# A change to a kernel

A Trainium2 kernel in raw Bass. Each change is traced through the code before it is run; then its result is given, and at the end why.

## The inputs

The reference program's inputs, by name, type and shape:

~~~text
L0_attn_x: float32 [8, 256, 128]
L0_attn_wq: float32 [128, 128]
L0_attn_bq: float32 [128]
L0_attn_wk: float32 [32, 128]
L0_attn_bk: float32 [32]
L0_attn_wv: float32 [32, 128]
L0_attn_bv: float32 [32]
L0_attn_wo: float32 [128, 128]
L0_attn_bo: float32 [128]
L0_ffn_gate_w: float32 [128, 8]
L0_ffn_gate_up_w: float32 [8, 128, 512]
L0_ffn_down_w: float32 [8, 256, 128]
L1_attn_Wq: float32 [128, 128]
L1_attn_bq: float32 [128]
L1_attn_Wk: float32 [128, 128]
L1_attn_bk: float32 [128]
L1_attn_Wv: float32 [128, 128]
L1_attn_bv: float32 [128]
L1_attn_Wo: float32 [128, 128]
L1_ffn_w_gate: float32 [352, 128]
L1_ffn_w_up: float32 [352, 128]
L1_ffn_w_down: float32 [128, 352]
~~~

## The kernel

This version passes the check below. Parts that the changes do not touch are left out, as marked.

~~~python
from contextlib import ExitStack
import numpy as np
import concourse.bass as bass
from concourse import mybir
F32 = mybir.dt.float32
F16 = mybir.dt.float16
BF16 = mybir.dt.bfloat16
U16 = mybir.dt.uint16
U32 = mybir.dt.uint32
ALU = mybir.AluOpType
ACT = mybir.ActivationFunctionType
AX_X = mybir.AxisListType.X
P = 128
ROWS = 8
TOK = 256
QT = TOK // P
D = 128
H, HD = 16, 8
KV0 = 4
GRP = 4
SLOTS = H // GRP
E, FF = 8, 256
FC = FF // P
NF = 352
NCH = [(0, 128), (128, 128), (256, 96)]
BLK = 16
EPS = 1e-5
W_UP = 64.0
M_ONE = 1024.0
# ... lines 30 to 126 stand in the diff
class Plan:
    def __init__(self, steps):
        self.at = {}
        self.count = {}
        for kind, takes in UNITS.items():
            n = 0
            for step in steps:
# ... lines 134 to 141 left out
class Section:
    def __init__(self, steps, row, before, turns):
        self.steps, self.row = steps, row
        self.plan = Plan(steps)
        self.base = {}
        for kind in UNITS:
            self.base[kind] = before[kind] // 2 + (turns * (self.plan.count[kind] // 2))
    def unit(self, kind, step, n=0):
        k = self.plan.at[kind, step] + n
        return k % 2, self.base[kind] + (k // 2 + 1)
def sections(eng):
    before = {k: 0 for k in UNITS}
    def past(section, times=1):
        for k in UNITS:
            before[k] += times * section.plan.count[k]
    s = Section(FRONT_STEPS, -1, before, 0)
    yield s
    past(s)
# ... lines 160 to 169 stand in the diff
    yield Section(TAIL, ROWS, before, 0)
class Chain:
    def __init__(self, eng, sem, in_loop):
        self.eng, self.sem, self.in_loop = eng, sem, in_loop
        self.base, self.k = 0, 0
    def section(self, steps, turn):
# ... lines 176 to 183 stand in the diff
            self.base, self.k = self.moved, 0
    def __call__(self, ins):
        self.k += 1
        ins.then_inc(self.sem, 1)
        self.eng.wait_ge(self.sem, self.base + self.k)
DVE_LOOP = 64
POOL_LOOP = 0
def two_layers(nc, a, out):
    with ExitStack() as ctx:
# ... lines 193 to 196 left out
        def sem(name):
            return ctx.enter_context(nc.semaphore(name))
        def dram(name, shape, dt):
            return nc.dram_tensor(name, shape, dt, kind="Internal").ap()
        ring = [ps(f"ring{n}", [P, 2, QT, TOK]) for n in range(2)]
        side = [ps(f"side{n}", [P, 512]) for n in range(2)]
        pvb = ps("pvb", [P, 2, TOK])
        acc = ps("acc", [P, 512])
        ident = sb("ident", [P, P])
# ... lines 206 to 210 left out
        wo = [sb(f"wo{l}", [P, D]) for l in range(2)]
# ... lines 212 to 217 left out
        wgu = sb("wgu", [P, E * 2 * FF])
        wgu16 = sb("wgu16", [P, 2, E * 2 * FF], F16)
        wdn = sb("wdn", [P, E * FC, D])
        fraw = sb("fraw", [P, 3, 2, D])
        draw = sb("draw", [P, NF])
        fqt = sb("fqt", [P, 6, D])
        dq = sb("dq", [P, NF])
        wgT, wuT = sb("wgT", [P, NF]), sb("wuT", [P, NF])
        wdT = sb("wdT", [P, 3, D])
        half = sb("half", [P, QT])
        unused = sb("unused", [P, 4])
        xin, xres, x1, xkeep, xout = (sb(n, [P, QT, D]) for n in ("xin", "xres", "x1", "xkeep", "xout"))
# ... lines 230 to 257 left out
        sgf, hf = sb("sgf", [P, QT, NF]), sb("hf", [P, QT, NF])
        hq = sb("hq", [P, QT, NF])
        hqT = sb("hqT", [P, QT, 3, P])
        xq, xqT = sb("xq", [P, QT, D]), sb("xqT", [P, TOK])
        fam, frs = sb("fam", [P, 32]), sb("frs", [P, 32])
        fv = sb("fv", [P, NF])
        f16 = [sb(f"f16_{n}", [P, NF], BF16) for n in range(4)]
        q_d = [dram(f"q_d{l}", (H, 3, HD, TOK), F16) for l in range(2)]
        k_d = [dram(f"k_d{l}", ([KV0, H][l], 3, HD, TOK), F16) for l in range(2)]
        m_d = [dram(f"m_d{l}", (2, H * QT, P), F16) for l in range(2)]
        p_d = dram("p_d", (E * QT, P), F32)
        side_full, side_read = [sem("side_full0"), sem("side_full1")], [sem("side_read0"), sem("side_read1")]
        ring_full, ring_read = [sem("ring_full0"), sem("ring_full1")], [sem("ring_read0"), sem("ring_read1")]
# ... lines 271 to 281 stand in the diff
        rstd_set = [sem(f"rstd_set{l}") for l in range(2)]
        xn_set = [sem(f"xn_set{l}") for l in range(2)]
        xT16_set = sem("xT16_set")
        hi_set = [sem(f"hi_set{l}") for l in range(2)]
        lo_set = sem("lo_set")
        qk_stored = [sem(f"qk_stored{l}") for l in range(2)]
        qk_stacked = [sem(f"qk_stacked{l}") for l in range(2)]
        rope_set = sem("rope_set")
        mhi_set = [sem(f"mhi_set{l}") for l in range(2)]
        m_stored = [sem(f"m_stored{l}") for l in range(2)]
        m_stacked = [sem(f"m_stacked{l}") for l in range(2)]
        gap_set, gap_exp, pw_set = sem("gap_set"), sem("gap_exp"), sem("pw_set")
        p_stored, p_spread = sem("p_stored"), sem("p_spread")
        sg_set, sgp_set, down_done = sem("sg_set"), sem("sgp_set"), sem("down_done")
        hq_set, xq_set = sem("hq_set"), sem("xq_set")
        out_stored = sem("out_stored")
        dve_step, pool_step = sem("dve_step"), sem("pool_step")
        x_v = a["x"].rearrange("b (q p) d -> b p q d", p=P)
        out_v = out.rearrange("b (q p) d -> b p q d", p=P)
        block = ctx.enter_context(nc.Block())
        loads = [
            (ident[:], a["ident"]), (cols[:], a["cols"]), (gate_w[:], a["gate_w"]), (iota8[:], a["iota8"]),
            (wq[0][:], a["wq0"]), (wk[0][:], a["wk0"]), (wv[0][:], a["wv0"]),
            (wgu[:], a["wgu"].rearrange("e d f -> d e f")), (bo[:], a["bo"].partition_broadcast(P)),
            (wdn[:], a["wdn"].rearrange("e (c p) d -> p (e c) d", p=P)),
            (fraw[:, 0:2, 0, :], a["w_gate"][0:256, :].rearrange("(c p) d -> p c d", p=P)),
            (fraw[0:96, 2, 0, :], a["w_gate"][256:NF, :]),
            (fraw[:, 0:2, 1, :], a["w_up"][0:256, :].rearrange("(c p) d -> p c d", p=P)),
            (fraw[0:96, 2, 1, :], a["w_up"][256:NF, :]), (draw[:], a["w_down"]),
            (wo[0][:], a["wo0"]), (wq[1][:], a["wq1"]), (wqs[:], a["wqs"]), (wk[1][:], a["wk1"]),
# ... lines 312 to 329 stand in the diff
                    q_src = q_d[l].rearrange("(s r) t d n -> r (t d) s n", r=GRP)[r]
                    if l == 0:
                        k_src = k_d[0].rearrange("s t d n -> (t d) s n")
                    else:
# ... lines 334 to 339 stand in the diff
                sp.dma_start(m_d[l].rearrange("c p n -> p c n"), m16[l][:]).then_inc(m_stored[l], 16)
                sp.wait_ge(m_stored[l], 16 * b + 16)
                src = m_d[l].rearrange("c (s r q) n -> r c s (q n)", r=GRP, q=QT)
                for r in range(GRP):
                    sp.dma_start(qst[l][32 * r + 24:32 * r + 26, :, :], src[r]).then_inc(m_stacked[l], 16)
            for sec in sections(sp):
                i = sec.row
                for step in sec.steps:
# ... lines 348 to 354 stand in the diff
                        sp.dma_start(p_d, pT[:]).then_inc(p_stored, 16)
                        sp.wait_ge(p_stored, 16 * (i + 1) + 16)
# ... lines 357 to 371 stand in the diff
                sp.wait_ge(qk_stored[l], 96 * ROWS)
                sp.wait_ge(m_stored[l], 16 * ROWS)
# ... lines 374 to 389 stand in the diff
                h, v = full
                pe.wait_ge(side_read[h], v - 1)
                return side[h], side_full[h]
            def x_turned(sec, step, src, b):
                bank, full = claim(sec.unit("side", step))
                for q in range(QT):
                    last = pe.transpose(bank[:, q * P:(q + 1) * P], src[:, q, :], ident[:])
                last.then_inc(full, 1)
            def scores(sec, l, n, b):
# ... lines 399 to 408 left out
                last.then_inc(ring_full[h], 1)
            def turned_scores(sec, l, n, b):
# ... lines 411 to 420 left out
                last.then_inc(ring_full[h], 1)
            def pv(sec, l, s, b, evacs):
# ... lines 423 to 428 left out
                for kt in range(QT):
                    for r in range(GRP):
                        w = vaug[0][:, kt, s, :] if l == 0 else vaug[1][:, kt, GRP * s + r, :]
                        last = pe.matmul(pvb[32 * r:32 * r + 32, s % 2, :], w, ex[:, h, r, kt, :],
                                         start=(kt == 0), stop=(kt == QT - 1))
                last.then_inc(group_done[h], 1)
            for sec in sections(pe):
# ... lines 436 to 442 stand in the diff
                        x_turned(sec, step, xn[l], b)
                    elif name == "rt":
                        h, v = sec.unit("side", ("xt", 0, 0))
                        pe.wait_ge(side_read[h], v)
                        bank, full = claim(sec.unit("side", step))
                        for q in range(QT):
                            last = pe.matmul(bank[:, q * E:(q + 1) * E], xnT[0][:, q * P:(q + 1) * P], gate_w[:],
                                             start=True, stop=True)
                        last.then_inc(full, 1)
                    elif name == "v":
                        w = wv[l].shape[1]
                        bank, full = claim(sec.unit("side", step))
                        for q in range(QT):
                            last = pe.matmul(bank[:, q * w:(q + 1) * w], xnT[l][:, q * P:(q + 1) * P], wv[l][:],
                                             start=True, stop=True)
                        last.then_inc(full, 1)
# ... lines 459 to 481 left out
                    elif name == "m":
# ... lines 483 to 485 left out
                        bank, full = claim(sec.unit("side", step))
                        pe.transpose(bank[0:H * QT, 0:P], nm[l][:].rearrange("p h q -> p (h q)"),
                                     ident[:]).then_inc(full, 1)
                    elif name == "st":
                        turned_scores(sec, l, n, b)
                    elif name == "pv":
                        lone = sec.steps is TAIL or sec.steps is FIRST
                        if sec.steps is FIRST:
                            before = 0
                        elif l == 0:
                            before = 2 + 4 * (i - 1)
                        else:
                            before = 4 + 4 * (i - 1) if sec.steps is not TAIL else 2 * (2 * ROWS - 1)
# ... lines 499 to 505 stand in the diff
                            at = e * 2 * FF + j * FF + f * P
                            o = bank[:, j * TOK:(j + 1) * TOK]
                            pe.matmul(o, wgu16[:, 0, at:at + P], xT16[:, 0, :], start=True, stop=False)
# ... lines 509 to 519 stand in the diff
                        last.then_inc(down_done, 1)
                    elif name == "fg":
                        for j, w in enumerate((wgT, wuT)):
                            bank, full = claim(sec.unit("side", step, j))
                            pe.matmul(bank[:, 0:NF], xqT[:, n * P:(n + 1) * P], w[:],
                                      start=True, stop=True).then_inc(full, 1)
                    elif name == "hqt":
                        pe.wait_ge(hq_set, 2 * (i - 1) + n + 1)
                        bank, full = claim(sec.unit("side", step))
                        for c, (lo, w) in enumerate(NCH):
                            last = pe.transpose(bank[0:w, c * P:(c + 1) * P], hq[:, n, lo:lo + w], ident[:])
                        last.then_inc(full, 1)
# ... lines 532 to 544 left out
                    elif name == "at":
                        for q in range(QT):
                            h, v = sec.unit("side", ("ot", l, q))
                            pe.wait_ge(side_read[h], v)
                        x_turned(sec, step, attn[l], b)
                    elif name == "wo":
                        if l == 1:
                            pe.wait_ge(acc_read, 2 * i if sec.steps is not TAIL else 2 * ROWS - 1)
                            if sec.steps is not TAIL:
                                pe.wait_ge(acc_read, 2 * i)
                            for q in range(QT):
                                h, v = sec.unit("side", ("hqt", 1, q))
                                pe.wait_ge(side_read[h], v)
                                for c, (lo, w) in enumerate(NCH):
                                    last = pe.matmul(acc[:, q * D:(q + 1) * D], hqT[0:w, q, c, :], wdT[0:w, c, :],
                                                     start=(q == 0 and c == 0), stop=False, skip_group_check=True)
                        h, v = sec.unit("side", ("at", l, 0))
                        pe.wait_ge(side_read[h], v)
                        for q in range(QT):
# ... lines 564 to 584 stand in the diff
                return side[h], side_read[h]
            for sec in sections(act):
                i = sec.row
                for step in sec.steps:
                    name, l, n = step
                    b = i - l
                    if name == "xt" and l == 0:
                        bank, read = filled(sec.unit("side", step))
                        act.wait_ge(xT16_set, i + 1)
                        act.activation(xT16[:, 0, :], bank[:, 0:TOK], ACT.Copy)
                        act.activation(xnT[0][:], bank[:, 0:TOK], ACT.Copy).then_inc(read, 1)
                    elif name == "xt":
                        bank, read = filled(sec.unit("side", step))
                        act.activation(xnT[1][:], bank[:, 0:TOK], ACT.Copy).then_inc(read, 1)
                    elif name == "qk":
                        bank, _ = filled(sec.unit("side", step))
                        act.wait_ge(qk_stored[0], 96 * (i + 1))
                        act.activation(qk16[0][:, 0, :], bank[:, 0:TOK], ACT.Identity, bias=bq[0])
                        act.activation(qk16[0][0:KV0 * HD, 2, :], bank[0:KV0 * HD, TOK:2 * TOK], ACT.Identity,
                                       bias=bk[0]).then_inc(hi_set[0], 1)
                    elif name == "rope":
# ... lines 606 to 612 stand in the diff
                        bank, read = filled(sec.unit("side", step))
                        act.wait_ge(p_stored, 16 * (i + 1))
                        act.activation(pT[:], bank[0:E * QT, 0:P], ACT.Copy).then_inc(read, 1)
                    elif name == "m":
                        bank, _ = filled(sec.unit("side", step))
                        act.activation(m16[l][:, 0, :], bank[0:H * QT, 0:P], ACT.Copy,
                                       scale=1.0 / M_ONE).then_inc(mhi_set[l], 1)
                    elif name == "st":
                        h, v = sec.unit("ring", step)
                        g, gv = sec.unit("group", ("pv", l, n // 2))
                        act.wait_ge(ring_full[h], v)
# ... lines 624 to 628 left out
                    elif name == "ev":
                        for s in (2 * n, 2 * n + 1):
                            g, gv = sec.unit("group", ("pv", l, s))
                            act.wait_ge(group_done[g], gv)
                        act.activation(osb[l][:, 2 * n:2 * n + 2, :], pvb[:], ACT.Copy).then_inc(pv_read, 1)
                    elif name == "at":
                        bank, read = filled(sec.unit("side", step))
# ... lines 636 to 643 stand in the diff
                        bank, read = filled(sec.unit("side", step, 0))
                        act.activation(sgf[:, n, :], bank[:, 0:NF], ACT.Silu).then_inc(read, 1)
                    elif name == "hqt":
                        bank, read = filled(sec.unit("side", step))
                        act.wait_ge(acc_read, 2 * i - 1)
                        act.activation(hqT[:, n, 0:2, :], bank[:, 0:2 * P].rearrange("p (c t) -> p c t", c=2),
                                       ACT.Copy)
                        act.activation(hqT[0:96, n, 2, :], bank[0:96, 2 * P:3 * P], ACT.Copy).then_inc(read, 1)
                    elif name == "xqt":
                        bank, read = filled(sec.unit("side", step))
                        act.activation(xqT[:], bank[:, 0:TOK], ACT.Copy).then_inc(read, 1)
        @block.gpsimd
        def _(pool):
            link = Chain(pool, pool_step, POOL_LOOP)
            link(pool.memset(half[:], -0.5))
            pool.memset(kst[0][:], M_ONE)
            pool.memset(kst[1][:], M_ONE)
            for l in range(2):
# ... lines 662 to 668 stand in the diff
                for step in sec.steps:
                    name, l, n = step
                    if name == "ln":
                        b = i + 1 if l == 0 else i
                        pool.wait_ge(stats_set[l], b + 1)
                        pool.tensor_tensor(rstd[l][:], veps[l][:], half[:], ALU.pow).then_inc(rstd_set[l], 1)
                    elif name == "xt" and l == 0:
                        h, v = sec.unit("side", step)
                        pool.wait_ge(side_read[h], v)
# ... lines 678 to 698 stand in the diff
                        for j in range(2):
                            h, v = sec.unit("side", ("q", 1, j))
                            pool.wait_ge(side_read[h], v)
                        pool.tensor_tensor(rot[:], rt1[:], rt2[:], ALU.add).then_inc(rope_set, 1)
                        pool.wait_ge(hi_set[1], i + 1)
                        pool.wait_ge(rope_set, i + 1)
                        pool.tensor_tensor(qk16[1][:, 1:4:2, :], rot[:], qk16[1][:, 0:4:2, :],
                                           ALU.subtract).then_inc(lo_set, 1)
        @block.vector
        def _(dve):
            link = Chain(dve, dve_step, DVE_LOOP)
            def quantize(dst, src, w, parts=P, done=None):
                nb = w // BLK
                def blocks(t):
                    return t.rearrange("p (n k) -> p n k", k=BLK)
                def flat(t):
                    return t[0:parts, 0:w]
                am, rs = fam[0:parts, 0:nb], frs[0:parts, 0:nb]
                link(dve.tensor_reduce(am, blocks(src), AX_X, ALU.max, apply_absolute_value=True))
                link(dve.tensor_scalar(am, am, 1.0 / 6.0, 1e-12, ALU.mult, ALU.max))
                link(dve.reciprocal(rs, am))
                link(dve.scalar_tensor_tensor(blocks(flat(fv)), blocks(src), PRED,
                                              rs[:, :, None].broadcast_to([parts, nb, BLK]), ALU.mult, ALU.mult))
                v, d, m, c = (flat(t) for t in f16)
                upper = flat(fv).bitcast(U16).rearrange("p (n t) -> p n t", t=2)[:, :, 1]
                link(dve.tensor_scalar(v.bitcast(U16), upper, 1, None, ALU.bitwise_or))
                link(dve.tensor_scalar(m, v, 2.0, -2.0, ALU.min, ALU.max))
                link(dve.tensor_scalar(m, m, 1.5 * 2.0 ** 22, -1.5 * 2.0 ** 22, ALU.add, ALU.add))
                link(dve.tensor_scalar(d.bitcast(U16), v.bitcast(U16), 0x20, None, ALU.add))
                link(dve.tensor_scalar(d.bitcast(U16), d.bitcast(U16), 0xFFC0, None, ALU.bitwise_and))
                link(dve.tensor_scalar(c, d, 2.0, -2.0, ALU.min, ALU.max))
                link(dve.tensor_tensor(d, d, c, ALU.subtract))
                link(dve.tensor_tensor(m, m, d, ALU.add))
                last = dve.tensor_tensor(blocks(dst), blocks(m), am[:, :, None].broadcast_to([parts, nb, BLK]),
                                         ALU.mult)
                if done is None:
                    link(last)
# ... lines 736 to 751 stand in the diff
                return side[h], side_read[h]
            def settle():
                dve.memset(unused[:, 0:1], 0.0)
            def layernorm(l, src, b):
                for q in range(QT):
                    link(dve.bn_stats(stats[:, q, :], src[:, q, :]))
# ... lines 758 to 762 left out
                for q in range(QT):
                    last = dve.tensor_scalar(xn[l][:, q, :], src[:, q, :], mv[l][:, q, 0:1], rstd[l][:, q:q + 1],
                                             ALU.subtract, ALU.mult)
                last.then_inc(xn_set[l], 1)
            def route():
# ... lines 768 to 773 left out
                dve.tensor_tensor(rw[:, 0, :], mx[:, :, 1], mx[:, :, 0], ALU.subtract).then_inc(gap_set, 1)
            def weigh(b):
                dve.wait_ge(gap_exp, b + 1)
                link(dve.tensor_scalar(rw[:, 2, :], rw[:, 1, :], 1.0, W_UP, ALU.add, ALU.mult))
                link(dve.reciprocal(rw[:, 3, :], rw[:, 2, :]))
                link(dve.tensor_tensor(rw[:, 4, :], rw[:, 3, :], rw[:, 1, :], ALU.mult))
                for q in range(QT):
                    link(dve.tensor_scalar(pa[:], iota8[:], mif[:, q, 0:1], rw[:, 3, q:q + 1],
                                           ALU.is_equal, ALU.mult))
                    link(dve.tensor_scalar(pw[:, :, q], iota8[:], mif[:, q, 1:2], rw[:, 4, q:q + 1],
                                           ALU.is_equal, ALU.mult))
                    last = dve.tensor_tensor(pw[:, :, q], pw[:, :, q], pa[:], ALU.add)
                    if q < QT - 1:
                        link(last)
                last.then_inc(pw_set, 1)
            for sec in sections(dve):
                i = sec.row
# ... lines 791 to 797 stand in the diff
                            layernorm(0, xin, i + 1)
                        else:
                            dve.wait_ge(acc_full, 1 if sec.steps is FIRST else 2 * i)
                            if sec.steps is not FIRST:
                                dve.wait_ge(xkeep_set, i)
                            last = dve.tensor_tensor(x1[:], acc[:, 0:TOK].rearrange("p (q d) -> p q d", q=QT),
                                                     xres[:], ALU.add)
                            last.then_inc(acc_read, 1)
                            dve.wait_ge(acc_read, 1 if sec.steps is FIRST else 2 * i)
                            layernorm(1, x1, i)
                    elif name == "rt":
                        bank, read = filled(sec.unit("side", step))
                        h, v = sec.unit("side", step)
# ... lines 811 to 818 stand in the diff
                        dve.tensor_copy(vaug[l][:, :, :, 0:HD],
# ... lines 820 to 826 stand in the diff
                        t = qk16[0]
                        link(dve.scalar_tensor_tensor(t[:, 1, :], bank[:, 0:TOK], bq[0], t[:, 0, :],
                                                      ALU.add, ALU.subtract))
                        dve.scalar_tensor_tensor(t[0:kh, 3, :], bank[0:kh, TOK:2 * TOK], bk[0], t[0:kh, 2, :],
                                                 ALU.add, ALU.subtract).then_inc(read, 1)
                    elif name == "q":
                        bank, read = filled(sec.unit("side", step))
# ... lines 834 to 837 left out
                        dve.scalar_tensor_tensor(rt2[:, n, :], bank[:, TOK:2 * TOK], bias_s, ropes[:],
                                                 ALU.add, ALU.mult).then_inc(read, 1)
# ... lines 840 to 843 left out
                    elif name == "s":
                        h, v = sec.unit("ring", step)
                        dve.wait_ge(ring_full[h], v)
                        dve.tensor_reduce(nm[l][:, 2 * n:2 * n + 2, :], ring[h][:], AX_X, ALU.max,
                                          negate=True).then_inc(ring_read[h], 1)
                    elif name == "m":
                        bank, read = filled(sec.unit("side", step))
# ... lines 851 to 861 stand in the diff
                        h, v = sec.unit("side", ("fg", 1, n), 0)
                        dve.wait_ge(side_read[h], v)
                        bank, read = filled(sec.unit("side", ("fg", 1, n), 1))
                        dve.tensor_tensor(hf[:, n, :], bank[:, 0:NF], sgf[:, n, :], ALU.mult).then_inc(read, 1)
# ... lines 866 to 872 stand in the diff
                        link(dve.reciprocal(rden[:, 2 * l + n, :], heads[:, :, HD]))
                        dve.tensor_tensor(attn[l][:, n, :].rearrange("p (h d) -> p h d", d=HD), heads[:, :, 0:HD],
                                          rden[:, 2 * l + n, :, None].broadcast_to([P, H, HD]), ALU.mult).then_inc(read, 1)
                    elif name == "wo" and l == 1:
                        dve.wait_ge(acc_full, 2 * i + 1 if sec.steps is not TAIL else 2 * ROWS)
                        dve.wait_ge(xkeep_set, i)
                        dve.wait_ge(out_stored, 16 * i)
                        dve.tensor_tensor(xout[:], acc[:, 0:TOK].rearrange("p (q d) -> p q d", q=QT), xkeep[:],
                                          ALU.add).then_inc(acc_read, 1)
                    elif name == "even" and ("side", step) in sec.plan.at:
                        bank, read = filled(sec.unit("side", step))
                        dve.tensor_scalar(unused[:, 1:2], bank[:, 0:1], 0.0, None, ALU.add).then_inc(read, 1)
# ... lines 885 to 919 left out
~~~

## The check

Each version is built for the chip and then run in the instruction-level simulator with its race detector on. The run must end, and the outputs must be finite and agree with the reference within bounds. A version can fail by a data race, a semaphore race, a deadlock, NaN or inf, wrong values, a read of memory that it has not written, or a refusal by the build. The simulator fills memory that was never written with NaN and refuses most reads of bytes that still belong to an earlier tile. The race detector takes semaphore waits and drains, with what follows from them, as order. Queue order serves between TensorE's matmuls and transposes, except in the row-tile case below; on another engine it does not order a compute instruction's write after an earlier compute instruction's read, whatever the distance. It also counts as data races, when nothing orders them, two engines on one PSUM bank and 32-partition quadrant, reads included; two matmuls from different row tiles of one tiling mode into one bank and quadrant; and two Pool instructions in which different Q7 cores both read or both write the same 16 partitions, the cores being counted from each operand's start partition. A wait on an engine's compute instruction covers its earlier compute instructions. Most reads of SBUF or PSUM bytes last written under another tensor's name are refused, padding included.

## Change 1, to the kernel above

~~~diff
--- before.py
+++ after.py
@@ -30,97 +30,124 @@
 PAIRS = H // 2
 SCALE = [HD ** -0.5, float(1.0 / np.sqrt(np.float32(D)))]
 PRED = float(np.float32(1.0) - np.float32(2.0 ** -24))
+def experts(l1_end, ffn, extra):
+    out = []
+    def add(on, *step):
+        if on:
+            out.append(step)
+    used = 0
+    def use(c, between=()):
+        nonlocal used
+        first = used
+        for k in range(first, c + 1):
+            out.append(("hid", 0, k))
+        out.extend(between)
+        for k in range(first, c + 1):
+            out.append(("down", 0, k))
+        used = max(used, c + 1)
+    add(l1_end, "ot", 1, 0)
+    out.append(("s", 0, 0))
+    add(l1_end, "ot", 1, 1)
+    add(ffn, "v", 1, 0)
+    out.append(("s", 0, 1))
+    add(l1_end, "at", 1, 0)
+    add(ffn, "fg", 1, 0)
+    out.append(("s", 0, 2))
+    add(l1_end, "wo", 1, 0)
+    add(ffn, "keep", 1, 0)
+    add(ffn, "fh", 1, 0)
+    add(ffn, "fg", 1, 1)
+    out.append(("s", 0, 3))
+    add(ffn, "fh", 1, 1)
+    for c in range(E * FC):
+        out.append(("moe", 0, c))
+        pair = [("s", 0, 4 + c // 2)] if c % 2 == 0 and 4 + c // 2 < PAIRS else []
+        if c == 8:
+            use(c, [("m", 0, 0)])
+        else:
+            use(c - 1, pair)
+        if c == 10:
+            add(ffn, "hq", 1, 0)
+        if c == 13:
+            add(ffn, "hq", 1, 1)
+        out.extend(extra.get(c, []))
+    use(E * FC - 1)
+    return out
 def body(l0, l1, nxt):
     out = []
     def add(on, *step):
         if on:
             out.append(step)
-    pairs = [(l0, "s", 0, n) for n in range(PAIRS)] + [(l1, "s", 1, n) for n in range(PAIRS)]
-    add(l1, "keep", 1, 0)
-    for n in range(QT):
-        add(l1, "fg", 1, n)
-        add(*pairs[n])
-        add(l1, "fh", 1, n)
-    left = pairs[QT:]
-    used = 0
-    for c in range(E * FC):
-        add(l0, "moe", 0, c)
-        if c < len(left):
-            add(*left[c])
-        if used < c:
-            add(l0, "moeh", 0, used)
-            used += 1
-        if c < len(left) and left[c][1:] == ("s", 0, PAIRS - 1):
-            add(l0, "m", 0, 0)
-            add(l0, "moeh", 0, used)
-            used += 1
-    if used < E * FC:
-        add(l0, "moeh", 0, used)
-    add(l1, "m", 1, 0)
-    add(nxt, "ln", 0, 0)
-    add(l0, "st", 0, 0)
-    add(l1, "hq", 1, 0)
-    add(l0, "st", 0, 1)
-    add(nxt, "xt", 0, 0)
-    add(l0, "st", 0, 2)
-    add(l0, "pv", 0, 0)
-    add(l1, "hq", 1, 1)
-    add(l0, "st", 0, 3)
-    add(nxt, "rt", 0, 0)
-    add(l0, "st", 0, 4)
-    add(l0, "pv", 0, 1)
-    add(l0, "ev", 0, 0)
-    add(l0, "st", 0, 5)
-    add(l0, "st", 0, 6)
-    add(l0, "pv", 0, 2)
-    add(l0, "st", 0, 7)
-    add(l1, "st", 1, 0)
+    for n in range(PAIRS):
+        add(l0, "st", 0, n)
+        add(l0 and n in (2, 4, 6), "pv", 0, n // 2 - 1)
+        add(l0 and n == 5, "ev", 0, 0)
+        add(l1, "s", 1, n)
+        add(nxt and n == 0, "ln", 0, 0)
+        add(nxt and n == 1, "xt", 0, 0)
+        add(nxt and n == 2, "rt", 0, 0)
+        add(nxt and n == 4, "wt", 0, 0)
+        add(nxt and n == 5, "pt", 0, 0)
+        add(l1 and n in (3, 6), "hqt", 1, n // 6)
     add(l0, "pv", 0, 3)
     add(l0, "ev", 0, 1)
+    add(l1, "m", 1, 0)
     add(nxt, "qk", 0, 0)
-    add(nxt, "pt", 0, 0)
-    add(l1, "st", 1, 1)
     add(l0, "ot", 0, 0)
     add(l0, "ot", 0, 1)
     add(nxt, "v", 0, 0)
+    add(l0, "at", 0, 0)
+    add(l0, "wo", 0, 0)
+    add(l0, "ln", 1, 0)
+    add(l1, "st", 1, 0)
+    add(l1, "st", 1, 1)
+    add(l0, "xt", 1, 0)
     add(l1, "st", 1, 2)
     add(l1, "pv", 1, 0)
-    add(l0, "at", 0, 0)
+    add(l0, "q", 1, 0)
+    add(l0, "q", 1, 1)
     add(l1, "st", 1, 3)
-    add(l0, "wo", 0, 0)
-    add(l0, "ln", 1, 0)
+    add(l0, "rope", 1, 0)
+    add(l0, "xq", 1, 0)
     add(l1, "st", 1, 4)
     add(l1, "pv", 1, 1)
     add(l1, "ev", 1, 0)
-    add(l1, "hqt", 1, 0)
     add(l1, "st", 1, 5)
-    add(l1, "hqt", 1, 1)
-    add(l0, "xt", 1, 0)
     add(l1, "st", 1, 6)
     add(l1, "pv", 1, 2)
-    add(l0, "xq", 1, 0)
+    add(l0, "xqt", 1, 0)
     add(l1, "st", 1, 7)
-    add(l0, "q", 1, 0)
-    add(l0, "q", 1, 1)
     add(l1, "pv", 1, 3)
     add(l1, "ev", 1, 1)
-    add(l0, "rope", 1, 0)
-    add(l1, "ot", 1, 0)
-    add(l1, "ot", 1, 1)
-    add(l0, "xqt", 1, 0)
-    add(l1, "at", 1, 0)
-    add(l0, "v", 1, 0)
-    add(l1, "wo", 1, 0)
+    if nxt:
+        out += experts(l1, l0, {})
+    else:
+        add(l1, "ot", 1, 0)
+        add(l1, "ot", 1, 1)
+        add(l0, "v", 1, 0)
+        add(l1, "at", 1, 0)
+        add(l0, "fg", 1, 0)
+        add(l1, "wo", 1, 0)
+        add(l0, "keep", 1, 0)
+        add(l0, "fh", 1, 0)
+        add(l0, "fg", 1, 1)
+        add(l0, "fh", 1, 1)
+        add(l0, "hq", 1, 0)
+        add(l0, "hq", 1, 1)
     add(True, "even", 0, 0)
     return out
-FRONT_STEPS = [s for s in body(False, False, True)]
+FP4 = {4: [("fp4w", 1, 0)], 7: [("fp4w", 1, 1)], 10: [("fp4w", 1, 2)]}
+FRONT_STEPS = [("ln", 0, 0), ("xt", 0, 0), ("rt", 0, 0), ("qk", 0, 0), ("wt", 0, 0), ("v", 0, 0), ("pt", 0, 0)]
+FRONT_STEPS += experts(False, False, FP4)
+FRONT_STEPS += [("fp4t", 1, 0), ("fp4t", 1, 1), ("fp4t", 1, 2), ("even", 0, 0)]
 FIRST = body(True, False, True)
 MIDDLE = body(True, True, True)
+SIXTH = body(True, True, True)
 LAST = body(True, True, False)
 TAIL = body(False, True, False)
 UNITS = {
     "side": {"fg": 2, "moe": 1, "m": 1, "xt": 1, "rt": 1, "qk": 1, "pt": 1, "v": 1, "ot": 1,
-             "at": 1, "hqt": 1, "q": 1, "xqt": 1},
+             "at": 1, "hqt": 1, "q": 1, "xqt": 1, "fp4t": 1},
     "ring": {"s": 1, "st": 1},
     "group": {"pv": 1},
 }
@@ -160,10 +187,13 @@
     s = Section(FIRST, 0, before, 0)
     yield s
     past(s)
-    with eng.Fori(1, ROWS - 1) as i:
+    with eng.Fori(1, ROWS - 2) as i:
         s = Section(MIDDLE, i, before, i - 1)
         yield s
-    past(s, ROWS - 2)
+    past(s, ROWS - 3)
+    s = Section(SIXTH, ROWS - 2, before, 0)
+    yield s
+    past(s)
     s = Section(LAST, ROWS - 1, before, 0)
     yield s
     past(s)
@@ -176,8 +206,8 @@
         self.moved = self.base + self.k
         if steps is MIDDLE:
             self.base, self.k = self.moved + turn * self.in_loop, 0
-            self.after = self.moved + (ROWS - 2) * self.in_loop
-        elif steps is LAST:
+            self.after = self.moved + (ROWS - 3) * self.in_loop
+        elif steps is SIXTH:
             assert self.k == self.in_loop, ("instructions in the loop", self.k)
             self.base, self.k = self.after, 0
         else:
@@ -271,11 +301,9 @@
         group_done = [sem("group_done0"), sem("group_done1")]
         pv_read = sem("pv_read")
         acc_full, acc_read = sem("acc_full"), sem("acc_read")
-        weights_in = sem("weights_in")
+        early_in, weights_in = sem("early_in"), sem("weights_in")
         wgu_split = sem("wgu_split")
         fp4_weights = sem("fp4_weights")
-        fp4_turned = sem("fp4_turned")
-        fp4_copied = sem("fp4_copied")
         consts_set = sem("consts_set")
         x_loaded, xres_set, xkeep_set = sem("x_loaded"), sem("xres_set"), sem("xkeep_set")
         stats_set = [sem(f"stats_set{l}") for l in range(2)]
@@ -312,18 +340,21 @@
             (wks[:], a["wks"]), (wv[1][:], a["wv1"]), (wo[1][:], a["wo1"]),
             (ropec[:], a["ropec"]),
         ]
-        WEIGHTS = 16 * len(loads)
+        EARLY = 9
+        EARLY_IN, LATE_IN = 16 * EARLY, 16 * (len(loads) - EARLY)
         @block.sync
         def _(sp):
             sp.dma_start(xin[:], x_v[0]).then_inc(x_loaded, 16)
-            for dst, src in loads:
-                sp.dma_start(dst, src).then_inc(weights_in, 16)
+            for n, (dst, src) in enumerate(loads):
+                sp.dma_start(dst, src).then_inc(early_in if n < EARLY else weights_in, 16)
             sp.dma_start(ropes[:], a["ropes"]).then_inc(out_stored, 16)
-            def stack_qk(l, b, done):
+            def stack_qk(l, b, done, stacks_read):
                 sp.wait_ge(*done)
                 for src, dst, order in ((qk16[l][:, 0:2, :], q_d[l], (0, 0, 1)),
                                         (qk16[l][0:k_d[l].shape[0] * HD, 2:4, :], k_d[l], (0, 1, 0))):
                     for t, half_of in enumerate(order):
+                        if stacks_read and dst is k_d[l] and t == 2:
+                            sp.wait_ge(*stacks_read)
                         sp.dma_start(dst[:, t, :, :], src[:, half_of, :]).then_inc(qk_stored[l], 16)
                 sp.wait_ge(qk_stored[l], 96 * b + 96)
                 for r in range(GRP):
@@ -334,6 +365,12 @@
                         k_src = k_d[1].rearrange("(s r) t d n -> r (t d) s n", r=GRP)[r]
                     for dst, src in ((kst[l], k_src), (qst[l], q_src)):
                         sp.dma_start(dst[32 * r:32 * r + 24, :, :], src).then_inc(qk_stacked[l], 16)
+            def last_turned(sec, l):
+                step = ("st", l, PAIRS - 1)
+                if step not in sec.steps:
+                    return None
+                h, v = sec.unit("ring", step)
+                return ring_full[h], v
             def stack_m(l, b, end):
                 h, v = end
                 sp.wait_ge(side_read[h], v)
@@ -348,7 +385,7 @@
                     name, l, n = step
                     if name == "qk":
                         h, v = sec.unit("side", step)
-                        stack_qk(0, i + 1, (side_read[h], v))
+                        stack_qk(0, i + 1, (side_read[h], v), last_turned(sec, 0))
                     elif name == "pt":
                         h, v = sec.unit("side", step)
                         sp.wait_ge(side_read[h], v)
@@ -357,15 +394,14 @@
                         sp.dma_start(pb[:], p_d.rearrange("(e q) n -> e (q n)", q=QT).partition_broadcast(P)
                                      ).then_inc(p_spread, 16)
                     elif name == "rope":
-                        stack_qk(1, i, (lo_set, i + 1))
+                        stack_qk(1, i, (lo_set, i + 1), last_turned(sec, 1))
                     elif name == "m":
-                        stack_m(l, i - l, sec.unit("side", step))
-                    elif name == "s" and (l, n) == (0, 4):
-                        if sec.steps is not LAST:
-                            sp.wait_ge(xres_set, i + 1)
-                            sp.dma_start(xin[:], x_v[i + 1]).then_inc(x_loaded, 16)
+                        stack_m(l, [i + 1, i - 1][l], sec.unit("side", step))
+                    elif name == "moe" and n == 0 and sec.steps is not SIXTH:
+                        sp.wait_ge(xres_set, i + 2)
+                        sp.dma_start(xin[:], x_v[i + 2]).then_inc(x_loaded, 16)
                     elif name == "wo" and l == 1:
-                        sp.wait_ge(acc_read, 2 * (i - 1) + 2 + (0 if sec.steps is TAIL else 1))
+                        sp.wait_ge(acc_read, 2 * i + (0 if sec.steps is TAIL else 1))
                         sp.dma_start(out_v[i - 1], xout[:]).then_inc(out_stored, 16)
             sp.wait_ge(out_stored, 16 * ROWS + 16)
             for l in range(2):
@@ -374,16 +410,7 @@
             sp.wait_ge(p_stored, 16 * ROWS)
         @block.tensor
         def _(pe):
-            pe.wait_ge(weights_in, WEIGHTS)
-            pe.wait_ge(fp4_weights, 1)
-            for j, src in enumerate(("g", "u")):
-                for c, (lo, w) in enumerate(NCH):
-                    last = pe.transpose(side[j][:, lo:lo + w], fqt[0:w, 3 * j + c, :], ident[0:w, 0:w])
-                last.then_inc(fp4_turned, 1)
-            for c, (lo, w) in enumerate(NCH):
-                last = pe.transpose(acc[0:w, c * P:(c + 1) * P], dq[:, lo:lo + w], ident[:])
-            last.then_inc(fp4_turned, 1)
-            pe.wait_ge(fp4_copied, 4)
+            pe.wait_ge(early_in, EARLY_IN)
             pe.wait_ge(consts_set, 1)
             pe.wait_ge(wgu_split, 2)
             def claim(full):
@@ -436,7 +463,7 @@
                 i = sec.row
                 for step in sec.steps:
                     name, l, n = step
-                    b = i - l
+                    b = [i + 1, i - 1][l] if name in ("s", "m") else i - l
                     if name == "xt":
                         b = i + 1 if l == 0 else i
                         pe.wait_ge(xn_set[l], b + 1)
@@ -499,7 +526,7 @@
                         pv(sec, l, n, b, before + n // 2)
                     elif name == "moe":
                         if n == 0:
-                            pe.wait_ge(xT16_set, i + 1)
+                            pe.wait_ge(xT16_set, i + 2)
                         bank, full = claim(sec.unit("side", step))
                         e, f = divmod(n, FC)
                         for j in range(2):
@@ -509,11 +536,13 @@
                             pe.matmul(o, wgu16[:, 0, at:at + P], xT16[:, 1, :], start=False, stop=False)
                             last = pe.matmul(o, wgu16[:, 1, at:at + P], xT16[:, 0, :], start=False, stop=True)
                         last.then_inc(full, 1)
-                    elif name == "moeh":
+                    elif name == "down":
                         h, v = sec.unit("side", ("moe", 0, n))
                         pe.wait_ge(side_read[h], v)
-                        if n == 0 and sec.steps is not FIRST:
-                            pe.wait_ge(acc_read, 1 + 2 * (i - 1))
+                        if n == 0 and sec.steps is FRONT_STEPS:
+                            pe.wait_ge(weights_in, LATE_IN)
+                        elif n == 0:
+                            pe.wait_ge(acc_read, 1 + 2 * i)
                         for q in range(QT):
                             last = pe.matmul(acc[:, q * D:(q + 1) * D], hT[:, n % 2, q * P:(q + 1) * P], wdn[:, n, :],
                                              start=(n == 0 and q == 0), stop=False, skip_group_check=True)
@@ -564,21 +593,23 @@
                             last = pe.matmul(acc[:, q * D:(q + 1) * D], attnT[l][:, q * P:(q + 1) * P], wo[l][:],
                                              start=False, stop=True, skip_group_check=True)
                         last.then_inc(acc_full, 1)
+                    elif name == "fp4t":
+                        pe.wait_ge(fp4_weights, n + 1)
+                        bank, full = claim(sec.unit("side", step))
+                        for c, (lo, w) in enumerate(NCH):
+                            if n < 2:
+                                last = pe.transpose(bank[:, lo:lo + w], fqt[0:w, 3 * n + c, :], ident[0:w, 0:w])
+                            else:
+                                last = pe.transpose(bank[0:w, c * P:(c + 1) * P], dq[:, lo:lo + w], ident[:])
+                        last.then_inc(full, 1)
                     elif name == "even" and ("side", step) in sec.plan.at:
                         h, v = sec.unit("side", step)
                         pe.wait_ge(side_read[h], v - 1)
                         pe.transpose(side[h][:, 0:P], ident[:], ident[:]).then_inc(side_full[h], 1)
         @block.scalar
         def _(act):
-            act.wait_ge(weights_in, WEIGHTS)
+            act.wait_ge(early_in, EARLY_IN)
             act.activation(wgu16[:, 0, :], wgu[:], ACT.Copy, scale=W_UP).then_inc(wgu_split, 1)
-            for j, dst in enumerate((wgT, wuT)):
-                act.wait_ge(fp4_turned, j + 1)
-                act.activation(dst[:], side[j][:, 0:NF], ACT.Copy).then_inc(fp4_copied, 1)
-            act.wait_ge(fp4_turned, 3)
-            act.activation(wdT[:, 0:2, :], acc[:, 0:2 * P].rearrange("p (c d) -> p c d", c=2),
-                           ACT.Copy).then_inc(fp4_copied, 1)
-            act.activation(wdT[0:96, 2, :], acc[0:96, 2 * P:3 * P], ACT.Copy).then_inc(fp4_copied, 1)
             def filled(unit):
                 h, v = unit
                 act.wait_ge(side_full[h], v)
@@ -606,7 +637,15 @@
                         act.wait_ge(rope_set, i + 1)
                         act.wait_ge(qk_stored[1], 96 * i)
                         act.activation(qk16[1][:, 0:4:2, :], rot[:], ACT.Copy).then_inc(hi_set[1], 1)
-                    elif name == "rt":
+                    elif name == "fp4t":
+                        bank, read = filled(sec.unit("side", step))
+                        if n < 2:
+                            act.activation((wgT, wuT)[n][:], bank[:, 0:NF], ACT.Copy).then_inc(read, 1)
+                        else:
+                            act.activation(wdT[:, 0:2, :], bank[:, 0:2 * P].rearrange("p (c d) -> p c d", c=2),
+                                           ACT.Copy)
+                            act.activation(wdT[0:96, 2, :], bank[0:96, 2 * P:3 * P], ACT.Copy).then_inc(read, 1)
+                    elif name == "wt":
                         act.wait_ge(gap_set, i + 2)
                         act.activation(rw[:, 1, :], rw[:, 0, :], ACT.Exp).then_inc(gap_exp, 1)
                     elif name == "pt":
@@ -636,8 +675,8 @@
                         act.activation(attnT[l][:], bank[:, 0:TOK], ACT.Identity, bias=bv[l]).then_inc(read, 1)
                     elif name == "moe":
                         bank, _ = filled(sec.unit("side", step))
-                        if not (sec.steps is FIRST and n < 2):
-                            act.wait_ge(sgp_set, E * FC * i + n - 1)
+                        if not (sec.steps is FRONT_STEPS and n < 2):
+                            act.wait_ge(sgp_set, E * FC * (i + 1) + n - 1)
                         act.activation(sg[:, n % 2, :], bank[:, 0:TOK], ACT.Silu,
                                        scale=1.0 / W_UP).then_inc(sg_set, 1)
                     elif name == "fg":
@@ -662,7 +701,7 @@
                 link(pool.memset(vaug[l][:], 0.0))
             pool.memset(vaug[0][:, :, :, HD:HD + 1], 1.0)
             pool.memset(vaug[1][:, :, :, HD:HD + 1], 1.0).then_inc(consts_set, 1)
-            pool.wait_ge(weights_in, WEIGHTS)
+            pool.wait_ge(early_in, EARLY_IN)
             for sec in sections(pool):
                 i = sec.row
                 link.section(sec.steps, i - 1)
@@ -678,21 +717,23 @@
                         pool.tensor_tensor(xT16[:, 1, :], xnT[0][:], xT16[:, 0, :], ALU.subtract).then_inc(xT16_set, 1)
                     elif name == "moe":
                         if n == 0:
-                            pool.wait_ge(p_spread, 16 * i + 16)
-                            pool.wait_ge(x_loaded, 16 * i + 16)
-                            if sec.steps is not FIRST:
-                                pool.wait_ge(acc_read, 2 * i - 1)
+                            pool.wait_ge(p_spread, 16 * i + 32)
+                            pool.wait_ge(x_loaded, 16 * i + 32)
+                            if sec.steps is FIRST:
+                                pool.wait_ge(acc_read, 1)
+                            elif sec.steps is not FRONT_STEPS:
+                                pool.wait_ge(acc_read, 2 * i)
                             for q in range(QT):
                                 last = pool.tensor_tensor(xres[:, q, :], xin[:, q, :], bo[:], ALU.add)
                             last.then_inc(xres_set, 1)
-                        pool.wait_ge(sg_set, E * FC * i + n + 1)
+                        pool.wait_ge(sg_set, E * FC * (i + 1) + n + 1)
                         if n >= 2:
                             h, v = sec.unit("side", ("moe", 0, n - 2))
                             pool.wait_ge(side_read[h], v)
                         pool.tensor_tensor(sgp[:, n % 2, :], sg[:, n % 2, :], pb[:, n // FC, :],
                                            ALU.mult).then_inc(sgp_set, 1)
                     elif name == "keep":
-                        pool.wait_ge(acc_read, 2 * i - 1)
+                        pool.wait_ge(acc_read, 2 * i + 1)
                         pool.tensor_tensor(unused[:, 2:3], half[:, 0:1], half[:, 0:1], ALU.add)
                         pool.tensor_copy(xkeep[:], x1[:]).then_inc(xkeep_set, 1)
                     elif name == "rope":
@@ -736,16 +777,11 @@
                 else:
                     last.then_inc(done[0], 1)
                     dve.wait_ge(done[0], done[1])
-            dve.wait_ge(weights_in, WEIGHTS)
-            dve.wait_ge(out_stored, 16)
-            for j in range(2):
-                for c, (lo, w) in enumerate(NCH):
-                    quantize(fqt[0:w, 3 * j + c, :], fraw[0:w, c, j, :], D, w)
-            quantize(dq[:], draw[:], NF, done=(fp4_weights, 1))
-            dve.wait_ge(wgu_split, 1)
-            dve.scalar_tensor_tensor(wgu16[:, 1, :], wgu[:], W_UP, wgu16[:, 0, :], ALU.mult,
-                                     ALU.subtract).then_inc(wgu_split, 1)
-            dve.wait_ge(consts_set, 1)
+            dve.wait_ge(early_in, EARLY_IN)
+            def split_experts():
+                dve.wait_ge(wgu_split, 1)
+                dve.scalar_tensor_tensor(wgu16[:, 1, :], wgu[:], W_UP, wgu16[:, 0, :], ALU.mult,
+                                         ALU.subtract).then_inc(wgu_split, 1)
             def filled(unit):
                 h, v = unit
                 dve.wait_ge(side_full[h], v)
@@ -791,7 +827,7 @@
                 link.section(sec.steps, i - 1)
                 for step in sec.steps:
                     name, l, n = step
-                    b = i - l
+                    b = [i + 1, i - 1][l] if name in ("s", "m") else i - l
                     if name == "ln":
                         if l == 0:
                             dve.wait_ge(x_loaded, 16 * (i + 1) + 16)
@@ -811,8 +847,20 @@
                         dve.tensor_copy(lg[:], bank[:, 0:QT * E].rearrange("p (q e) -> p q e", e=E)).then_inc(read, 1)
                         dve.wait_ge(read, v)
                         route()
-                    elif name == "pt":
-                        pass
+                        if sec.steps is FRONT_STEPS:
+                            split_experts()
+                    elif name == "wt":
+                        weigh(i + 1)
+                    elif name == "fp4w":
+                        if n == 0:
+                            dve.wait_ge(weights_in, LATE_IN)
+                            dve.wait_ge(out_stored, 16)
+                        if n < 2:
+                            for c, (lo, w) in enumerate(NCH):
+                                quantize(fqt[0:w, 3 * n + c, :], fraw[0:w, c, n, :], D, w,
+                                         done=(fp4_weights, n + 1) if c == len(NCH) - 1 else None)
+                        else:
+                            quantize(dq[:], draw[:], NF, done=(fp4_weights, 3))
                     elif name == "v":
                         w = [KV0, H][l]
                         bank, read = filled(sec.unit("side", step))
@@ -820,7 +868,6 @@
                                         bank[:, 0:QT * w * HD].rearrange("p (q h d) -> p q h d", q=QT, d=HD)
                                         ).then_inc(read, 1)
                     elif name == "qk":
-                        weigh(i + 1)
                         bank, read = filled(sec.unit("side", step))
                         kh = KV0 * HD
                         dve.wait_ge(hi_set[0], i + 2)
@@ -851,11 +898,11 @@
                         dve.wait_ge(mhi_set[l], b + 1)
                         dve.scalar_tensor_tensor(m16[l][:, 1, :], bank[0:H * QT, 0:P], 1.0 / M_ONE, m16[l][:, 0, :],
                                                  ALU.mult, ALU.subtract).then_inc(read, 1)
-                    elif name == "moeh":
+                    elif name == "hid":
                         h, v = sec.unit("side", ("moe", 0, n))
-                        dve.wait_ge(sgp_set, E * FC * i + n + 1)
-                        if not (sec.steps is FIRST and n < 2):
-                            dve.wait_ge(down_done, E * FC * i + n - 1)
+                        dve.wait_ge(sgp_set, E * FC * (i + 1) + n + 1)
+                        if not (sec.steps is FRONT_STEPS and n < 2):
+                            dve.wait_ge(down_done, E * FC * (i + 1) + n - 1)
                         dve.tensor_tensor(hT[:, n % 2, :], side[h][:, TOK:2 * TOK], sgp[:, n % 2, :],
                                           ALU.mult).then_inc(side_read[h], 1)
                     elif name == "fh":
@@ -866,7 +913,7 @@
                     elif name == "hq":
                         h, v = sec.unit("side", ("fg", 1, n), 1)
                         dve.wait_ge(side_read[h], v)
-                        quantize(hq[:, n, :], hf[:, n, :], NF, done=(hq_set, 2 * (i - 1) + n + 1))
+                        quantize(hq[:, n, :], hf[:, n, :], NF, done=(hq_set, 2 * i + n + 1))
                     elif name == "ot":
                         bank, read = filled(sec.unit("side", step))
                         heads = bank[:].rearrange("p (h c) -> p h c", c=32)
~~~

### Trace

1. The hunks, in order.
- Schedule: new `experts`; `body` is reordered; `moeh` becomes `hid` and `down`; new steps `wt`, `fp4w`, `fp4t`; `FRONT_STEPS` gains the expert loop; `SIXTH` is new; `fp4t` takes one `side` unit.
- `sections`: `Fori(1, ROWS - 2)`, then `SIXTH` at row 6.
- `Chain.section`: `after` uses `ROWS - 3`; the assert moves to `SIXTH`.
- Semaphores: `early_in` added; `fp4_turned` and `fp4_copied` removed.
- SP: loads split into `EARLY_IN` and `LATE_IN`; `stack_qk` gains `stacks_read`.
- SP: `last_turned` returns a `ring_full` value; both `stack_qk` calls pass it.
- SP: row of `stack_m`; the `xin` load moves to `moe` 0.
- PE prologue: the FP4 transposes and their waits go; the `consts_set` and `wgu_split` waits stay.
- PE steps: `b` for `s` and `m`, `xT16_set`, `down`, `fp4t`.
- ACT: prologue, `fp4t`, `wt`, `sgp_set` count.
- Pool: `early_in`; counts in `moe` and `keep`.
- DVE: prologue quantizes and `consts_set` wait removed; `split_experts`, `b`, `wt`, `fp4w`, `hid`, `hq_set` count.

2. Section counts. The loop runs i = 1..5, five turns, equal to `ROWS - 3`. `SIXTH` is a separate list, so `steps is SIXTH` differs from `steps is MIDDLE`. `MIDDLE` still holds two `ln`, one `rt`, one `weigh`, one `qk`, two `q`, one `xq`, two `hq` and four `ot`, so the linked count stays at `DVE_LOOP = 64`. With `PAIRS = 8`, `experts` emits `s 0` for 0..3, then 4..7 at c = 0, 2, 4, 6, an even ring count. `Plan` lines 134 to 141 are left out.

3. Load split. The first nine loads are `ident`, `cols`, `gate_w`, `iota8`, `wq[0]`, `wk[0]`, `wv[0]`, `wgu`, `bo`. `EARLY_IN` = 144 is the full count, and the Trainium skill, "DMA: Bandwidth & Descriptors", says only the full count shows that data landed. PE first reads `wdn` in `down` 0, behind `pe.wait_ge(weights_in, LATE_IN)`. DVE waits for the same value in `fp4w` 0 before reading `fraw`.

4. PE prologue. After the change TensorE runs:
`pe.wait_ge(early_in, EARLY_IN)`, `pe.wait_ge(consts_set, 1)`, `pe.wait_ge(wgu_split, 2)`, and only then the section loop.
The first is met by the loads. The second is met by Pool's last `memset` of `vaug[1]`. Who brings `wgu_split` to 2?
- ACT: `act.activation(wgu16[:, 0, :], wgu[:], ...).then_inc(wgu_split, 1)` in its prologue gives 1.
- DVE: `scalar_tensor_tensor(wgu16[:, 1, :], ...).then_inc(wgu_split, 1)` gives 2. Before the change it stood in the DVE prologue. Now it is inside `split_experts`, whose only printed call is in the `rt` branch, under `if sec.steps is FRONT_STEPS`.

5. DVE up to that call. `FRONT_STEPS` begins `ln`, `xt`, `rt`. In `ln` DVE waits `x_loaded` ≥ 16, runs `layernorm(0, xin, 0)` and raises `xn_set[0]` to 1. It has no printed branch for `xt`. In `rt` its first line is `bank, read = filled(sec.unit("side", step))`, which is `dve.wait_ge(side_full[h], v)`. In the front plan `xt` is side unit 0 and `rt` is unit 1, so h = 1 and v = 1. The printed increments of `side_full` are all on TensorE instructions inside the section loop. The one needed here is `last.then_inc(full, 1)` after the `gate_w` matmuls of `rt`.

6. The cycle. PE stands at `wgu_split` ≥ 2 with the value 1 and has issued no matmul or transpose. DVE stands at `side_full[1]` ≥ 1 with the value 0, and `split_experts()` lies behind that wait in DVE's program. Could a third engine supply the missing increment?
- ACT, after its copy, waits `side_full[0]` ≥ 1 for `xt`.
- Pool, after the `rstd[0]` power, waits `side_read[0]` ≥ 1 for `xt`.
- SP, after the loads, waits in `stack_qk` on `side_read[0]` ≥ 2 for `qk`.
The passing wait of 2 matches exactly the two printed increments. All five engines stop, on every schedule.

7. Faults ahead of the stop. What runs is the loads, the Pool memsets, the ACT copy and one `layernorm`. ACT reads `wgu` behind `early_in`. Pool reads `half` after `link(pool.memset(half[:], -0.5))` and `veps[0]` after `stats_set[0]` ≥ 1. DVE reads `xin` behind `x_loaded`. The removed `dve.wait_ge(consts_set, 1)` guarded the write to `vaug`, which comes in `v` behind `side_full`, and so behind PE's own `consts_set` wait. `layernorm` lines 758 to 762 are left out. The printed lines show no race before the stop.

8. `acc`, had the run gone on. `FIRST`: `ln 1` brings `acc_read` to 1, and `down` 0 waits 1 + 2·0 = 1. Section i ≥ 1: `ln 1` gives 2i, `wo 1` gives 2i + 1, and `down` 0 waits 2i + 1. At i = 3 these are 6, 7, 7. `LAST` ends at 15; `TAIL` waits 15 on PE and SP waits 16. `keep` waits 2i + 1, which follows both the write of `x1` and the read of the old `xkeep`.

9. Expert loop slots. At c = 8 the order is `moe 8`, `hid 7`, `hid 8`, `m`, `down 7`, `down 8`. `m` claims the slot of `moe 7`, freed by `hid 7`, which stands earlier on DVE. `moe 9` claims the slot freed by `hid 8`. `hid` n waits `down_done` ≥ 16(i + 1) + n − 1, the `down` of n − 2, before reusing `hT[:, n % 2]`; at i = −1, n = 2 that is 1.

10. `xqT` for `fg`. No explicit wait is printed. In `FIRST` the side order is `xqt`, `v 1`, `fg` j = 0, so that claim is on the slot of `xqt` and `pe.wait_ge(side_read[h], v - 1)` covers ACT's copy. In `MIDDLE` the claim of `ot 1 1` does the same.

11. Stacks and `xin`. `rope` precedes `st 1 4..7`, but the writes to `kst[1]` and `qst[1]` follow `sp.wait_ge(*stacks_read)` on `ring_full` of `st 1 7`. Rows 1..7 of `x` load at i = −1..5, and `SIXTH` skips row 8. `hq_set` reaches 2i + n + 1 in section i, and `hqt` in section i + 1 waits for that number. The `pb` load follows `pt`, which PE issues after `down 15`, itself behind `hid 15` and Pool's last read of `pb`.

12. Weighing. Steps 8 to 11 close, and they are never reached. Steps 2 and 7 show no refusal or race that would come first, apart from lines that are not printed. The one certain fault is the cycle of step 6: `pe.wait_ge(wgu_split, 2)` ahead of all TensorE work, against `split_experts()` placed after DVE's wait for the `rt` matmuls. The forecast is a deadlock at the start of the front section.

Verdict before the run: it deadlocks (chance of passing: 2 in 100).

### Result

The version deadlocked.

~~~text
DeadlockException: Deadlock detected!
simulate(): machine quiescent with 18 timeline(s) still parked — deadlock:
  core 0 I-2591: parked on SemWait { wait: SyncWait { sync_type: semaphore, id: 100, ant_name: Some("side_full0"), wait_mode: sem_ge_imm, wait_value: Some(1), wait_reg: None }, receive_overhead_ns: 4 }
  core 0 I-3298: parked on SemWait { wait: SyncWait { sync_type: semaphore, id: 102, ant_name: Some("side_read0"), wait_mode: sem_ge_imm, wait_value: Some(1), wait_reg: None }, receive_overhead_ns: 35 }
  core 0 I-364: parked on SemWait { wait: SyncWait { sync_type: semaphore, id: 115, ant_name: Some("wgu_split"), wait_mode: sem_ge_imm, wait_value: Some(2), wait_reg: None }, receive_overhead_ns: 12 }
  core 0 I-3654: parked on SemWait { wait: SyncWait { sync_type: semaphore, id: 101, ant_name: Some("side_full1"), wait_mode: sem_ge_imm, wait_value: Some(1), wait_reg: None }, receive_overhead_ns: 7 }
[cut]
~~~

## Trying a fix

Step 6 found this cycle. The cut message shows I-364 parked on `wgu_split` for 2 (TensorE) and I-3654 on `side_full1` for 1 (DVE); ACT and Pool are parked on `side_full0` and `side_read0`. The TensorE wait belongs in `moe` 0, ahead of the first read of `wgu16`.

~~~diff
--- before.py
+++ after.py
@@ -413,5 +413,4 @@
             pe.wait_ge(early_in, EARLY_IN)
             pe.wait_ge(consts_set, 1)
-            pe.wait_ge(wgu_split, 2)
             def claim(full):
                 h, v = full
@@ -528,4 +527,5 @@
                         if n == 0:
                             pe.wait_ge(xT16_set, i + 2)
+                            pe.wait_ge(wgu_split, 2)
                         bank, full = claim(sec.unit("side", step))
                         e, f = divmod(n, FC)
~~~

TensorE can now run `xt` and `rt`, so DVE passes `side_full1`, reaches `split_experts()` and raises `wgu_split` to 2 before `moe` 0 needs it. Every matmul on `wgu16` still follows the wait, and later rows find it met. The risk is a second fault in the reordered schedule or in left-out lines, hidden until now; the printed counts that were retraced close, so a pass is more likely than not. Chance of passing: 76 in 100.

The patched version passed the check.

The run confirms that the cycle is gone and that the simulator reports no second fault; the patched version was not run on a chip. The patch cures the fault: the wait still precedes the matmuls on `wgu16`, and the load split and the reordered schedule stay. It gives up nothing of the change. The wait is repeated at `moe` 0 of later sections, where it is already met; the front section alone needs it.

## Why change 1 failed

The rule comes from the code: a wait on a semaphore ends only when its increments can run. Before the change both increments of `wgu_split` stood in prologues, and DVE's depended on no TensorE work: ahead of it DVE waited only for loads, for ACT's increment and for its own instructions. The change put it behind a wait that only TensorE's section loop can meet.

A chip would hang too (not run): the cycle holds on every schedule, and the Trainium skill, "Debugging Trainium Hangs", names unsatisfiable semaphore waits as a cause of hangs.

The trace in hindsight. Steps 4 to 6 decided it, and they hold. SP's wait on `side_read[0]` ≥ 2 is not among the printed lines of the message. Step 2's count of 64 rested on left-out lines (`route`, `layernorm`, `q`, `xq`), step 5's unit numbers on the left-out `Plan` lines, and step 7 on `layernorm` lines not printed. The result settles that the build accepted the version and that no race was reported before the stop. The trace named no second fault; the patched version keeps the orders and counts that steps 8 to 11 traced, and its pass supports those closures in the simulator only.

To carry over. When an increment moves to a later place in an engine's program, list every wait that now stands before it on that engine. Then check that no instruction which must meet those waits, directly or through another engine, itself stands behind a wait for the moved increment.
